# Placement of the per-iteration window search within the Vector engine's step of the GNN pipeline

A Trainium2 kernel in raw Bass, reviewed for correctness before it was run.

## The reference

~~~python
import numpy as np
import jax
import jax.numpy as jnp
def _softmax(x, axis=-1):
    return jax.nn.softmax(x, axis=axis)
def _gelu(x):
    return jax.nn.gelu(x, approximate=True)
def _silu(x):
    return jax.nn.silu(x)
def _sigmoid(x):
    return jax.nn.sigmoid(x)
def _layernorm(x, axis=-1, eps=1e-05):
    m = jnp.mean(x, axis=axis, keepdims=True)
    v = jnp.var(x, axis=axis, keepdims=True)
    return (x - m) / jnp.sqrt(v + eps)
def _scatter_add(tgt, idx, src, axis=0):
    return tgt.at[idx].add(src)
def _segment_sum(src, seg, n):
    return jax.ops.segment_sum(src, seg, n)
kernel_name = 'mk_gnn_resnorm_d1_gnn_r8_07de26'
def setup_inputs(seed: int=0):
    np.random.seed(seed)
    _w = jnp.asarray
    def _rec_inputs():
        import jax
        import jax.numpy as jnp
        _gk = jax.random.key(seed)
        x = -0.0005207 + 1.001 * jax.random.normal(jax.random.fold_in(_gk, 1), (12500, 64), jnp.float32)
        src = jax.random.randint(jax.random.fold_in(_gk, 2), (400000,), 0, 12500, jnp.int32)
        dst = jax.random.randint(jax.random.fold_in(_gk, 3), (400000,), 0, 12500, jnp.int32)
        _o = jnp.argsort(dst, stable=True)
        src = src[_o]
        dst = dst[_o]
        return (x, src, dst)
    x, src, dst = _rec_inputs()
    def _L0_gnn_setup():
        import jax, jax.numpy as jnp
        import numpy as np
        N_NODES = 4096
        DEG = 32
        IN_FEAT = 64
        HIDDEN = 64
        def _mab(x, y, in_w, in_b, out_w, out_b, ff_w, ff_b, y_mask=None):
            d = x.shape[-1]
            q = x @ in_w[:, :d] + in_b[:d]
            k = y @ in_w[:, d:2 * d] + in_b[d:2 * d]
            v = y @ in_w[:, 2 * d:] + in_b[2 * d:]
            s = jnp.einsum('bqd,bkd->bqk', q, k) / jnp.asarray(np.sqrt(d), x.dtype)
            if y_mask is not None:
                s = jnp.where(y_mask[:, None, :], s, -jnp.inf)
            a = jax.nn.softmax(s, axis=-1)
            o = jnp.einsum('bqk,bkd->bqd', a, v) @ out_w + out_b
            h = o + x
            return h + jax.nn.relu(h @ ff_w + ff_b)
        def _forward(x, w_lin, b_lin, enc_in_w, enc_in_b, enc_out_w, enc_out_b, enc_ff_w, enc_ff_b, pma_lin_w, pma_lin_b, pma_seed, pma_in_w, pma_in_b, pma_out_w, pma_out_b, pma_ff_w, pma_ff_b, dec_in_w, dec_in_b, dec_out_w, dec_out_b, dec_ff_w, dec_ff_b, edge_src, edge_dst, max_deg):
            n = x.shape[0]
            d = w_lin.shape[1]
            e = edge_src.shape[0]
            h = x @ w_lin + b_lin
            msg = h[edge_src]
            counts = jax.ops.segment_sum(jnp.ones((e,), jnp.int32), edge_dst, num_segments=n)
            starts = jnp.cumsum(counts) - counts
            pos = jnp.arange(e) - starts[edge_dst]
            dense = jnp.zeros((n, max_deg, d), h.dtype).at[edge_dst, pos].set(msg, mode='drop')
            mask = jnp.zeros((n, max_deg), bool).at[edge_dst, pos].set(True, mode='drop')
            xb = _mab(dense, dense, enc_in_w, enc_in_b, enc_out_w, enc_out_b, enc_ff_w, enc_ff_b, mask)
            xp = jax.nn.relu(xb @ pma_lin_w + pma_lin_b)
            seed = jnp.broadcast_to(pma_seed[None], (n, 1, d))
            p = _mab(seed, xp, pma_in_w, pma_in_b, pma_out_w, pma_out_b, pma_ff_w, pma_ff_b, mask)
            dd = _mab(p, p, dec_in_w, dec_in_b, dec_out_w, dec_out_b, dec_ff_w, dec_ff_b)
            out = jnp.nan_to_num(dd).reshape(n, d)
            return jax.nn.relu(out)
        key = jax.random.key(seed)
        ks = jax.random.split(key, 24)
        d = HIDDEN
        def w(k, shape):
            return jax.random.normal(k, shape, jnp.float32) * 0.05
        return {'x': jax.random.normal(ks[0], (N_NODES, IN_FEAT), jnp.float32), 'w_lin': w(ks[1], (IN_FEAT, d)), 'b_lin': w(ks[2], (d,)), 'enc_in_w': w(ks[3], (d, 3 * d)), 'enc_in_b': w(ks[4], (3 * d,)), 'enc_out_w': w(ks[5], (d, d)), 'enc_out_b': w(ks[6], (d,)), 'enc_ff_w': w(ks[7], (d, d)), 'enc_ff_b': w(ks[8], (d,)), 'pma_lin_w': w(ks[9], (d, d)), 'pma_lin_b': w(ks[10], (d,)), 'pma_seed': w(ks[11], (1, d)), 'pma_in_w': w(ks[12], (d, 3 * d)), 'pma_in_b': w(ks[13], (3 * d,)), 'pma_out_w': w(ks[14], (d, d)), 'pma_out_b': w(ks[15], (d,)), 'pma_ff_w': w(ks[16], (d, d)), 'pma_ff_b': w(ks[17], (d,)), 'dec_in_w': w(ks[18], (d, 3 * d)), 'dec_in_b': w(ks[19], (3 * d,)), 'dec_out_w': w(ks[20], (d, d)), 'dec_out_b': w(ks[21], (d,)), 'dec_ff_w': w(ks[22], (d, d)), 'dec_ff_b': w(ks[23], (d,)), 'edge_src': jax.random.randint(jax.random.fold_in(key, 99), (N_NODES * DEG,), 0, N_NODES), 'edge_dst': jnp.repeat(jnp.arange(N_NODES), DEG), 'max_deg': DEG}
    _L0_gnn_all = _L0_gnn_setup()
    _L0_gnn_in = {k: v for k, v in _L0_gnn_all.items() if k in ('w_lin', 'b_lin', 'enc_in_w', 'enc_in_b', 'enc_out_w', 'enc_out_b', 'enc_ff_w', 'enc_ff_b', 'pma_lin_w', 'pma_lin_b', 'pma_seed', 'pma_in_w', 'pma_in_b', 'pma_out_w', 'pma_out_b', 'pma_ff_w', 'pma_ff_b', 'dec_in_w', 'dec_in_b', 'dec_out_w', 'dec_out_b', 'dec_ff_w', 'dec_ff_b')}
    del _L0_gnn_all
    return {'x': x, 'src': src, 'dst': dst, 'L0_gnn_w_lin': _L0_gnn_in['w_lin'], 'L0_gnn_b_lin': _L0_gnn_in['b_lin'], 'L0_gnn_enc_in_w': _L0_gnn_in['enc_in_w'], 'L0_gnn_enc_in_b': _L0_gnn_in['enc_in_b'], 'L0_gnn_enc_out_w': _L0_gnn_in['enc_out_w'], 'L0_gnn_enc_out_b': _L0_gnn_in['enc_out_b'], 'L0_gnn_enc_ff_w': _L0_gnn_in['enc_ff_w'], 'L0_gnn_enc_ff_b': _L0_gnn_in['enc_ff_b'], 'L0_gnn_pma_lin_w': _L0_gnn_in['pma_lin_w'], 'L0_gnn_pma_lin_b': _L0_gnn_in['pma_lin_b'], 'L0_gnn_pma_seed': _L0_gnn_in['pma_seed'], 'L0_gnn_pma_in_w': _L0_gnn_in['pma_in_w'], 'L0_gnn_pma_in_b': _L0_gnn_in['pma_in_b'], 'L0_gnn_pma_out_w': _L0_gnn_in['pma_out_w'], 'L0_gnn_pma_out_b': _L0_gnn_in['pma_out_b'], 'L0_gnn_pma_ff_w': _L0_gnn_in['pma_ff_w'], 'L0_gnn_pma_ff_b': _L0_gnn_in['pma_ff_b'], 'L0_gnn_dec_in_w': _L0_gnn_in['dec_in_w'], 'L0_gnn_dec_in_b': _L0_gnn_in['dec_in_b'], 'L0_gnn_dec_out_w': _L0_gnn_in['dec_out_w'], 'L0_gnn_dec_out_b': _L0_gnn_in['dec_out_b'], 'L0_gnn_dec_ff_w': _L0_gnn_in['dec_ff_w'], 'L0_gnn_dec_ff_b': _L0_gnn_in['dec_ff_b']}
def reference(x, src, dst, L0_gnn_w_lin, L0_gnn_b_lin, L0_gnn_enc_in_w, L0_gnn_enc_in_b, L0_gnn_enc_out_w, L0_gnn_enc_out_b, L0_gnn_enc_ff_w, L0_gnn_enc_ff_b, L0_gnn_pma_lin_w, L0_gnn_pma_lin_b, L0_gnn_pma_seed, L0_gnn_pma_in_w, L0_gnn_pma_in_b, L0_gnn_pma_out_w, L0_gnn_pma_out_b, L0_gnn_pma_ff_w, L0_gnn_pma_ff_b, L0_gnn_dec_in_w, L0_gnn_dec_in_b, L0_gnn_dec_out_w, L0_gnn_dec_out_b, L0_gnn_dec_ff_w, L0_gnn_dec_ff_b):
    import jax
    import jax.numpy as jnp
    def _L0_gnn_ref(x, w_lin, b_lin, enc_in_w, enc_in_b, enc_out_w, enc_out_b, enc_ff_w, enc_ff_b, pma_lin_w, pma_lin_b, pma_seed, pma_in_w, pma_in_b, pma_out_w, pma_out_b, pma_ff_w, pma_ff_b, dec_in_w, dec_in_b, dec_out_w, dec_out_b, dec_ff_w, dec_ff_b, edge_src, edge_dst, max_deg):
        import jax, jax.numpy as jnp
        import numpy as np
        N_NODES = 4096
        DEG = 32
        IN_FEAT = 64
        HIDDEN = 64
        def _mab(x, y, in_w, in_b, out_w, out_b, ff_w, ff_b, y_mask=None):
            d = x.shape[-1]
            q = x @ in_w[:, :d] + in_b[:d]
            k = y @ in_w[:, d:2 * d] + in_b[d:2 * d]
            v = y @ in_w[:, 2 * d:] + in_b[2 * d:]
            s = jnp.einsum('bqd,bkd->bqk', q, k) / jnp.asarray(np.sqrt(d), x.dtype)
            if y_mask is not None:
                s = jnp.where(y_mask[:, None, :], s, -jnp.inf)
            a = jax.nn.softmax(s, axis=-1)
            o = jnp.einsum('bqk,bkd->bqd', a, v) @ out_w + out_b
            h = o + x
            return h + jax.nn.relu(h @ ff_w + ff_b)
        def _forward(x, w_lin, b_lin, enc_in_w, enc_in_b, enc_out_w, enc_out_b, enc_ff_w, enc_ff_b, pma_lin_w, pma_lin_b, pma_seed, pma_in_w, pma_in_b, pma_out_w, pma_out_b, pma_ff_w, pma_ff_b, dec_in_w, dec_in_b, dec_out_w, dec_out_b, dec_ff_w, dec_ff_b, edge_src, edge_dst, max_deg):
            n = x.shape[0]
            d = w_lin.shape[1]
            e = edge_src.shape[0]
            h = x @ w_lin + b_lin
            msg = h[edge_src]
            counts = jax.ops.segment_sum(jnp.ones((e,), jnp.int32), edge_dst, num_segments=n)
            starts = jnp.cumsum(counts) - counts
            pos = jnp.arange(e) - starts[edge_dst]
            dense = jnp.zeros((n, max_deg, d), h.dtype).at[edge_dst, pos].set(msg, mode='drop')
            mask = jnp.zeros((n, max_deg), bool).at[edge_dst, pos].set(True, mode='drop')
            xb = _mab(dense, dense, enc_in_w, enc_in_b, enc_out_w, enc_out_b, enc_ff_w, enc_ff_b, mask)
            xp = jax.nn.relu(xb @ pma_lin_w + pma_lin_b)
            seed = jnp.broadcast_to(pma_seed[None], (n, 1, d))
            p = _mab(seed, xp, pma_in_w, pma_in_b, pma_out_w, pma_out_b, pma_ff_w, pma_ff_b, mask)
            dd = _mab(p, p, dec_in_w, dec_in_b, dec_out_w, dec_out_b, dec_ff_w, dec_ff_b)
            out = jnp.nan_to_num(dd).reshape(n, d)
            return jax.nn.relu(out)
        return _forward(x, w_lin, b_lin, enc_in_w, enc_in_b, enc_out_w, enc_out_b, enc_ff_w, enc_ff_b, pma_lin_w, pma_lin_b, pma_seed, pma_in_w, pma_in_b, pma_out_w, pma_out_b, pma_ff_w, pma_ff_b, dec_in_w, dec_in_b, dec_out_w, dec_out_b, dec_ff_w, dec_ff_b, edge_src, edge_dst, max_deg)
    x = _layernorm(x + _L0_gnn_ref(x, L0_gnn_w_lin, L0_gnn_b_lin, L0_gnn_enc_in_w, L0_gnn_enc_in_b, L0_gnn_enc_out_w, L0_gnn_enc_out_b, L0_gnn_enc_ff_w, L0_gnn_enc_ff_b, L0_gnn_pma_lin_w, L0_gnn_pma_lin_b, L0_gnn_pma_seed, L0_gnn_pma_in_w, L0_gnn_pma_in_b, L0_gnn_pma_out_w, L0_gnn_pma_out_b, L0_gnn_pma_ff_w, L0_gnn_pma_ff_b, L0_gnn_dec_in_w, L0_gnn_dec_in_b, L0_gnn_dec_out_w, L0_gnn_dec_out_b, L0_gnn_dec_ff_w, L0_gnn_dec_ff_b, src, dst, 32), axis=-1)
    return x
_drawn_inputs = setup_inputs
def setup_inputs(seed=0):
    import zlib
    import numpy as np
    out = dict(_drawn_inputs(seed))
    spreads = {}
    factors = {'L0_gnn_w_lin': 8.0,
     'L0_gnn_b_lin': 8.0,
     'L0_gnn_enc_in_w': 8.0,
     'L0_gnn_enc_in_b': 8.0,
     'L0_gnn_enc_out_w': 8.0,
     'L0_gnn_enc_out_b': 8.0,
     'L0_gnn_enc_ff_w': 8.0,
     'L0_gnn_enc_ff_b': 21.806,
     'L0_gnn_pma_lin_w': 8.0,
     'L0_gnn_pma_lin_b': 61.632,
     'L0_gnn_pma_in_w': 5.657,
     'L0_gnn_pma_in_b': 3.52,
     'L0_gnn_pma_out_w': 3.57,
     'L0_gnn_pma_ff_w': 3.447,
     'L0_gnn_dec_in_w': 5.627,
     'L0_gnn_dec_in_b': 29.216,
     'L0_gnn_dec_out_w': 3.209,
     'L0_gnn_dec_ff_w': 3.044,
     'L0_gnn_pma_out_b': 8.0,
     'L0_gnn_pma_ff_b': 8.0,
     'L0_gnn_dec_out_b': 8.0,
     'L0_gnn_dec_ff_b': 8.0}
    for name, (base, spread) in spreads.items():
        noise = np.random.default_rng([zlib.crc32(name.encode()), seed]).standard_normal(out[name].shape)
        drawn = base * np.exp(spread * noise) if base else spread * noise
        out[name] = jnp.asarray(drawn.astype(out[name].dtype))
    for name, factor in factors.items():
        out[name] = (out[name] * factor).astype(out[name].dtype)
    return out
~~~

## The kernel before

This version passed the check below.

Parts that the change does not touch are left out, as marked.

~~~python
from contextlib import ExitStack
import concourse.bass as bass
from concourse import mybir
ALU = mybir.AluOpType
ACT = mybir.ActivationFunctionType
F32 = mybir.dt.float32
I32 = mybir.dt.int32
BF16 = mybir.dt.bfloat16
AX_X = mybir.AxisListType.X
P = 128
D = 64
DEG = 32
QUADS = P // DEG
OCT = 8
PAIRS = OCT // 2
OCTS_PER_IT = P // (QUADS * OCT)
RING = 8
MASKED = -3.0e38
FLT_MAX = 3.4028234663852886e38
EPS = 1e-5
SAMPLES = 1250
SAMPLE_TILES = 10
AHEAD = 2
L_Q = 1
L_SCORES = 2
L_SOFTMAX = 3
L_NORM = 4
L_ATTEND = 5
L_H2 = 6
L_FF = 6
L_PMA = 7
L_BACK = 8
L_MASK2 = 11
L_SEED = 12
L_SEED_T = 13
L_WEIGHTS = 14
L_POOL = 15
L_DEC1 = 16
L_DEC2 = 17
L_OUT = 18
L_Y = 19
class Step:
    def __init__(self, group, at, octets):
        self.group, self.at, self.looped, self.octets = group, at, not isinstance(group, int), octets
    def octet(self, lag):
        n = self.group * 8 + (self.at - lag)
        return n if self.looped else min(n, self.octets)
    def batch(self, lag):
        return self.group * 4 + (self.at - lag) // 2
    def iteration(self, lag):
        return self.group * 2 + (self.at - lag) // 4
    def round(self, lag):
        return self.group + (self.at - lag) // RING
    def slot(self, lag, n):
        return (self.at - lag) % n
    def has(self, lag):
        return self.looped or 0 <= self.at - lag < self.octets
    def has_batch(self, lag):
        return (self.at - lag) % 2 == 0 and (self.looped or 0 <= self.at - lag < self.octets)
    def has_iteration(self, lag):
        return (self.at - lag) % 4 == 0 and (self.looped or 0 <= self.at - lag < self.octets)
def wait(eng, sem, count):
    if isinstance(count, int) and count <= 0:
        return
    eng.wait_ge(sem, count)
def wait_apart(eng, sem, count, passed):
    if isinstance(count, int) and count <= 0:
        return
    eng.wait_ge(sem, count)
    if not isinstance(count, int):
        eng.sem_inc(passed, 1)
def gnn_kernel(nc, a, out):
    x, src, dst = a["x"], a["src"], a["dst"]
    w = {k[len("L0_gnn_"):]: v for k, v in a.items() if k.startswith("L0_gnn_")}
    N, E = x.shape[0], src.shape[0]
    ITS = -(-N // P)
    NPAD = ITS * P
    LAST = N - (ITS - 1) * P
    OCTETS = -(-N // (QUADS * OCT))
    STRIDE = E // SAMPLES
    WIN = STRIDE + DEG
    assert x.shape[1] == D and SAMPLES * STRIDE == E and STRIDE % DEG == 0 and WIN < 512 and ITS % 2 == 0
    SAMPLE_ROWS = SAMPLES // SAMPLE_TILES
    assert (SAMPLES - 1) // 16 * 16 == SAMPLES - 2
    BITS = 9
    def tiles_of(octet):
        if not isinstance(octet, int):
            return OCT
        return min(max(-(-N // QUADS) - octet * OCT, 0), OCT)
    LOOP_FROM = L_Y + 1
    GROUPS = (OCTETS - LOOP_FROM) // RING - 2
    LOOP_TO = LOOP_FROM + RING * GROUPS
    END = OCTETS + L_Y
    EARLY = (LOOP_TO - 1 - L_Y) // OCTS_PER_IT + 1
    NORM_PARTS = 7
    PARTS = [(EARLY * i // NORM_PARTS, EARLY * (i + 1) // NORM_PARTS) for i in range(NORM_PARTS)] + [(EARLY, ITS)]
    assert LOOP_TO + 1 + 2 * NORM_PARTS < END
    with ExitStack() as ctx:
        def sb(name, shape, dt=F32):
            return ctx.enter_context(nc.sbuf_tensor(name, shape, dt))
        def sem(name):
            return ctx.enter_context(nc.semaphore(name))
        win_table = nc.dram_tensor("win_table", (SAMPLES, 2 * WIN), I32).ap()
        gathered = sb("gathered", [P, RING, OCT * D])
        probs_diag = sb("probs_diag", [P, 2, 2 * OCT, P])
        qT = sb("qT", [P, 4, 512])
        avT = sb("avT", [P, 2, 512])
        xT = sb("xT", [P, RING, 512])
        h2 = sb("h2", [P, 2, 512])
        xb = sb("xb", [P, 2, 512])
        xp = sb("xp", [P, 2, 512])
        xp_rows = sb("xp_rows", [P, RING, 512])
        empty = sb("empty", [P, 512])
        consts = sb("consts", [P, 512])
# ... lines 115 to 126 left out
        share2 = sb("share2", [P, QUADS])
        weights2 = sb("weights2", [P, OCTS_PER_IT, OCT, QUADS])
        pool_part = sb("pool_part", [P, 512])
        pooled = sb("pooled", [P, D])
# ... lines 131 to 142 left out
        quad_of = sb("quad_of", [P, QUADS])
        tile_of = sb("tile_of", [P, OCT])
        iota_j = sb("iota_j", [P, DEG])
        iota_ji = sb("iota_ji", [P, DEG], I32)
# ... lines 147 to 165 left out
        COLS = ["b_lin", "ff_b", "pma_b", "seed", "bq2", "bk2", "bv2", "bo2", "bff2", "bv3", "bo3", "bff3",
# ... lines 167 to 186 left out
        ps = ctx.enter_context(nc.psum_tensor("ps", [P, 8, 512], F32))
        B_Q, B_HX, B_S, B_AV, B_FF, B_POOL, B_SEED = 0, 1, 2, 4, 5, 6, 7
# ... lines 189 to 218 left out
        counts_read = sem("counts_read")
        g_in = [sem(f"g_in{i}") for i in range(RING)]
        idx_ready = sem("idx_ready")
        q_ps = sem("q_ps")
# ... lines 223 to 276 left out
        def steps(eng, body):
            for t in range(LOOP_FROM):
                body(Step(0, t, OCTETS))
            with eng.Fori(0, GROUPS) as group:
                for k in range(RING):
                    body(Step(group, LOOP_FROM + k, OCTETS))
            for t in range(LOOP_TO, END + 1):
                body(Step(0, t, OCTETS))
        WEIGHT_LOADS = []
# ... lines 286 to 317 left out
        DIAG_LOADS = [(ff_diag[0:D, 0:D], w["enc_ff_w"]), (ff_diag[D:P, D:P], w["enc_ff_w"]),
                      (pma_diag[0:D, 0:D], w["pma_lin_w"]), (pma_diag[D:P, D:P], w["pma_lin_w"]),
                      (lin_diag[0:D, 0:D], w["w_lin"]), (lin_diag[D:P, D:P], w["w_lin"])]
        ALL_WEIGHTS = 16 * (len(WEIGHT_LOADS) + len(DIAG_LOADS))
        POOL_CONSTS = 3
        ROWS_PER_PART = 14
        ROW_PARTS = ITS // ROWS_PER_PART
# ... lines 325 to 359 left out
        ROWS_LOADED = 16 * (ROW_PARTS + 1)
        @block.gpsimd
        def _(pool):
# ... lines 363 to 378 left out
            def step(s):
                if not s.has(0):
                    return
                if s.has_iteration(-6) and (s.looped or s.at >= 2):
                    u = s.iteration(-6)
                    wait_apart(pool, idx_ready, u - 1, pool_passed)
                    gather_windows(u, s.slot(-6, RING) // OCTS_PER_IT,
                                   lambda sem_, count_: wait_apart(pool, sem_, count_, pool_passed))
                wait_apart(pool, av_ps, s.octet(RING - 1), pool_passed)
                if s.has_iteration(0):
                    wait_apart(pool, idx_ready, s.iteration(0) + 1, pool_passed)
                first = s.slot(0, RING) * OCT
                for t in range(tiles_of(s.octet(0))):
                    pool.indirect_dma_start(
                        out=gathered[:, s.slot(0, RING), t * D:(t + 1) * D], out_offset=None, in_=x,
                        in_offset=bass.IndirectOffsetOnAxis(
                            ap=idx[:, first // DEG, first % DEG + t:first % DEG + t + 1], axis=0),
                    ).then_inc(g_in[s.slot(0, RING)], 16)
            steps(pool, step)
        @block.tensor
        def _(pe):
# ... lines 400 to 436 left out
            def step(s):
                if s.has(0):
                    wait(pe, x_sb, s.octet(0))
                    landed = tiles_of(s.octet(0))
                    if landed:
                        pe.wait_ge(g_in[s.slot(0, RING)], s.round(0) * (16 * OCT) + 16 * landed)
                    for p in range(PAIRS):
                        mm = pe.transpose(ps[:, B_Q, p * P:(p + 1) * P],
                                          gathered[:, s.slot(0, RING), p * P:(p + 1) * P], ident[:, :])
                    mm.then_inc(x_ps, 1)
                if s.has(L_Q):
# ... lines 448 to 451 left out
                    wait(pe, x_sb, s.octet(L_Q - 1))
                    pe.matmul(ps[:, B_HX, :], q_diag[:, :], xT[:, s.slot(L_Q, RING), :], start=True, stop=True
                              ).then_inc(q_ps, 1)
                if s.has(L_PMA):
                    wait(pe, xb_sb, s.octet(L_PMA - 1))
                    pe.matmul(ps[:, B_FF, :], pma_diag[:, :], xb[:, s.slot(L_PMA, 2), :], start=True, stop=True
                              ).then_inc(pma_ps, 1)
                if s.has_iteration(L_DEC1):
                    fin_op(s, L_DEC1, pooled_ok, ps_fin[0:D, :], pooled, ident)
                if s.has_iteration(L_DEC2):
                    fin_op(s, L_DEC2, hid1_ok, ps_fin[0:D, :], mats["p_ff"], hid1)
                if s.has_iteration(L_OUT):
                    fin_op(s, L_OUT, hid2_ok, ps_fin[0:D, :], mats["d_ff"], hid2)
                if s.has_iteration(L_WEIGHTS):
                    wait(pe, p2_norm, s.iteration(L_WEIGHTS) + 1)
                    pe.transpose(ps_seedT, scores2[:, :], ident[:, :]).then_inc(seedT_ps, 1)
                if s.has(L_ATTEND):
# ... lines 469 to 471 left out
                    for p in range(PAIRS):
                        for h in range(2):
                            lo = (2 * p + h) * D
                            mm = pe.matmul(ps[D * h:D * h + D, B_AV, p * P:(p + 1) * P],
                                           gathered[:, s.slot(L_ATTEND, RING), lo:lo + D],
                                           probs_diag[:, s.slot(L_ATTEND, 4) // 2,
                                                      OCT * h + PAIRS * s.slot(L_ATTEND, 2) + p, :],
                                           start=True, stop=True)
                    mm.then_inc(av_ps, 1)
                if s.has_batch(L_SCORES):
                    wait(pe, p_norm, s.batch(L_SCORES))
                    wait_apart(pe, q_sb, s.octet(L_SCORES - 2), pe_passed)
                    if s.has_iteration(L_SCORES):
                        m = s.iteration(L_SCORES)
                        wait_apart(pe, count_ok, m + 1, pe_passed)
                        par = s.slot(L_SCORES, RING) // OCTS_PER_IT
                        pe.matmul(ps_counts[:, 0:QUADS], fold, count_quad[:, par, :], start=True, stop=True)
                        pe.matmul(ps_counts[:, QUADS:QUADS + 1], pool_perm, count[:, par, :], start=True, stop=True)
                    for par in range(2):
                        for p in range(PAIRS):
                            for q in range(QUADS):
                                for h in range(2):
                                    lo = p * P + DEG * q
                                    hi = D * h
                                    mm = pe.matmul(
                                        ps[DEG * q:DEG * q + DEG, B_S + h,
                                           (PAIRS * par + p) * DEG:(PAIRS * par + p + 1) * DEG],
                                        qT[hi:hi + D, s.slot(L_SCORES - par, 4), lo:lo + DEG],
                                        xT[hi:hi + D, s.slot(L_SCORES - par, RING), lo:lo + DEG],
                                        start=True, stop=True)
                    mm.then_inc(s_ps, 1)
                if s.has_iteration(L_POOL):
                    wait(pe, weights2_ok, s.iteration(L_POOL) + 1)
                    wait(pe, y_ok, s.iteration(L_POOL))
                    wait(pe, back_sb, s.octet(L_POOL - OCTS_PER_IT))
                    for c in range(OCTS_PER_IT):
                        mm = pe.matmul(ps[DEG * c:DEG * c + DEG, B_POOL, :],
                                       weights2[:, c].rearrange("p t a -> p (t a)"),
                                       xp_rows[:, (s.slot(L_POOL, RING) + c) % RING, :], start=True, stop=True)
                    mm.then_inc(pool_ps, 1)
                if s.has(L_FF):
# ... lines 513 to 516 left out
                if s.has(L_ATTEND):
                    wait(pe, av_sb, s.octet(L_ATTEND - 1))
                    pe.matmul(ps[:, B_AV, :], lin_diag[:, :], xT[:, s.slot(L_ATTEND, RING), :], start=True, stop=False)
                    pe.matmul(ps[:, B_AV, :], vo_diag[:, :], avT[:, s.slot(L_ATTEND, 2), :], start=False, stop=True
                              ).then_inc(vo_ps, 1)
                if s.has_iteration(L_DEC1):
                    fin_op(s, L_DEC1, pooledT_ok, ps_fin[0:D, :], mats["wvo2"], pooledT)
                if s.has_iteration(L_DEC2):
                    fin_op(s, L_DEC2, pvec_ok, ps_fin[0:D, :], mats["wvo3"], pvec)
                if s.has_iteration(L_OUT):
                    if s.has_iteration(L_WEIGHTS):
                        wait(pe, weights2_ok, s.iteration(L_WEIGHTS) + 1)
                    fin_op(s, L_OUT, decr_ok, ps_fin[:, 0:D], decr, ident)
                if s.has(L_BACK):
# ... lines 531 to 538 left out
                    mm.then_inc(back_ps, 1)
                    c = s.slot(L_BACK, OCTS_PER_IT)
                    if c == 0:
                        wait(pe, s2_sb, s.iteration(L_BACK))
                    for p in range(PAIRS):
                        mm = pe.matmul(ps_seed[DEG * c:DEG * c + DEG, :], seed_u[:, 6 - 2 * p:38 - 2 * p],
                                       xp[:, s.slot(L_BACK, 2), p * P:(p + 1) * P],
                                       start=(p == 0), stop=(p == PAIRS - 1))
                    mm.then_inc(seed_ps, 1)
            def fin_op(s, lag, ready, out_, lhs, rhs):
                wait_apart(pe, ready, s.iteration(lag) + 1, pe_passed)
                if rhs is ident:
                    mm = pe.transpose(out_, lhs[:, :], rhs[0:lhs.shape[0], 0:lhs.shape[0]])
# ... lines 552 to 556 left out
        def _(act):
# ... lines 558 to 564 left out
            def step(s):
                if s.has(0):
                    act.wait_ge(x_ps, s.octet(-1))
                    wait(act, vo_ps, s.octet(RING - 1))
                    copy(xT[:, s.slot(0, RING), :], ps[:, B_Q, :]).then_inc(x_sb, 1)
                if s.has(L_Q):
                    act.wait_ge(q_ps, s.octet(L_Q - 1))
                    wait(act, s_ps, s.batch(L_Q + 4) + 1)
                    nc.scalar.activation(qT[:, s.slot(L_Q, 4), :], ps[:, B_HX, :], ACT.Identity, bias=c_("q_b", P)
                                         ).then_inc(q_sb, 1)
                if s.has_iteration(L_DEC2):
                    wait(act, fin_ps, s.iteration(L_DEC2) * 6 + 2)
                    nc.scalar.activation(hid1[:, :], ps_fin[0:D, :], ACT.Identity, bias=c_("b1")).then_inc(hid1_ok, 1)
                if s.has_iteration(L_OUT):
                    wait(act, fin_ps, s.iteration(L_OUT) * 6 + 4)
                    nc.scalar.activation(hid2[:, :], ps_fin[0:D, :], ACT.Identity, bias=c_("b3")).then_inc(hid2_ok, 1)
                if s.has_iteration(L_SEED_T):
                    wait(act, s2_diff, s.iteration(L_SEED_T) + 1)
                    nc.scalar.activation(scores2[:, :], scores2[:, :], ACT.Exp).then_inc(p2_exp, 1)
                if s.has(L_PMA):
# ... lines 585 to 592 left out
                if s.has_batch(L_SOFTMAX):
                    wait(act, s_diff, s.batch(L_SOFTMAX) + 1)
                    nc.scalar.activation(ps_scores, ps_scores, ACT.Exp).then_inc(p_exp, 1)
                if s.has_iteration(L_DEC1):
                    wait(act, fin_ps, s.iteration(L_DEC1) * 6 + 1)
                    copy(pooledT[:, :], ps_fin[0:D, :]).then_inc(pooledT_ok, 1)
                if s.has(L_BACK):
                    act.wait_ge(back_ps, s.octet(L_BACK - 1))
                    wait(act, pool_ps, s.iteration(L_BACK) - 1)
                    copy(xp_rows[:, s.slot(L_BACK, RING), :], ps[:, B_HX, :]).then_inc(back_sb, 1)
                if not s.looped and s.at == LOOP_TO + 2:
                    deviation(0, EARLY, 1)
            def deviation(lo, hi, n):
# ... lines 606 to 611 left out
        def _(dve):
            V = nc.vector
# ... lines 614 to 648 left out
            def rows_of(u, h):
# ... lines 650 to 652 left out
                V.tensor_scalar(win_idx[:, h:h + 1], win_row[:, h:h + 1], -1.0, None, ALU.add
                                ).then_inc(win_idx_ready, 1)
            def search(u, h, rounds):
                dve.wait_ge(win_in[h], rounds * 16 + 16)
                dst_win = windows[:, h, 0:WIN]
# ... lines 658 to 682 left out
            def mark(ins):
                marked[0] += 1
                ins.then_inc(prep, 1)
                dve.wait_ge(prep, marked[0])
            V.tensor_reduce(fold.rearrange("p (c r) -> p c r", c=QUADS)[:, :, 0:OCT],
                            ident[:, :].rearrange("p (q c r) -> p c r q", q=QUADS, c=QUADS), AX_X, ALU.add)
            V.tensor_copy(pool_perm.rearrange("p (b a) -> p b a", a=QUADS),
                          ident[:, :].rearrange("p (a b) -> p b a", a=QUADS))
            link(V.tensor_reduce(quad_of[:, :], ident[:, :].rearrange("p (a j) -> p a j", j=DEG), AX_X, ALU.add))
            V.tensor_reduce(tile_of[:, :], ident[:, :].rearrange("p (c t a) -> p t c a", c=QUADS, t=OCT),
                            mybir.AxisListType.XY, ALU.add)
            V.tensor_copy(ps_iota, iota_j[:, :])
            dve.wait_ge(w_in, ALL_WEIGHTS)
            dve.wait_ge(prep_pe, 7)
            for t in (wo2[:, 0, :], wo2[:, 1, :]):
                V.tensor_copy(t, mats["enc_out"][:, :])
            V.tensor_copy(wlinT, ps[0:D, 3, 0:D])
            for i in range(2):
                V.tensor_copy(wkT2[:, i, :], ps[0:D, 3, D:2 * D])
                V.tensor_copy(wv23[:, i, :], ps[0:D, 3, (2 + i) * D:(3 + i) * D])
            V.tensor_tensor(c_("bq1"), ps[0:D, 4, 1:2], c_("bq1"), ALU.add)
            V.tensor_tensor(c_("bv1"), ps[0:D, 4, 2:3], c_("bv1"), ALU.add)
            link(V.tensor_scalar(c_("qs"), ps[0:D, 4, 0:1], c_("bq2"), D ** -0.5, ALU.add, ALU.mult))
            mark(V.tensor_copy(wide.rearrange("p a b -> p (a b)"), c_("qs").broadcast_to((D, P))))
            search(0, 0, 0)
            rows_of(AHEAD, 0)
            dve.wait_ge(prep_pe, 10)
            for i in range(2):
                V.tensor_copy(wqT2[:, i, :], ps[0:D, 5, 0:D])
                V.tensor_copy(wkT2_[:, i, :], ps[0:D, 5, D:2 * D])
                last = V.tensor_copy(wvT2[:, i, :], ps[0:D, 5, 2 * D:3 * D])
            mark(last)
            search(1, 1, 0)
            dve.wait_ge(prep_pe, 20)
            V.tensor_tensor(c_("bo1", P), c_("b_lin", P), c_("bo1", P), ALU.add).then_inc(dve_chain, 1)
            chained[0] += 1
            V.tensor_scalar(q_diag[0:D, 0:D], ps[0:D, 6, 0:D], D ** -0.5, None, ALU.mult)
            V.tensor_scalar(q_diag[D:P, D:P], ps[D:P, 6, 0:D], D ** -0.5, None, ALU.mult)
            V.tensor_scalar(c_("q_b", P), ps[:, 6, D:D + 1], D ** -0.5, None, ALU.mult)
            V.tensor_copy(vo_diag[0:D, 0:D], ps[0:D, 6, 2 * D:3 * D])
            V.tensor_copy(vo_diag[D:P, D:P], ps[D:P, 6, 2 * D:3 * D])
            V.tensor_copy(seed_u[0:D, 6:7], ps[0:D, 6, 3 * D + 1:3 * D + 2])
            V.tensor_copy(seed_u[D:P, 7:8], ps[D:P, 6, 3 * D + 1:3 * D + 2])
            V.tensor_copy(c_("c2", P), ps[:, 6, 3 * D + 2:3 * D + 3])
            V.tensor_tensor(c_("b3"), ps[0:D, 7, 2 * D + 1:2 * D + 2], c_("bo3"), ALU.add)
            link(V.tensor_tensor(c_("b1"), ps[0:D, 7, 2 * D:2 * D + 1], c_("bo2"), ALU.add))
            V.tensor_tensor(c_("bo1", P), ps[:, 6, 3 * D:3 * D + 1], c_("bo1", P), ALU.add)
            link(V.tensor_tensor(c_("b1"), c_("b1"), c_("seed"), ALU.add))
            for t, n in ((ff_diag, P), (mats["p_ff"], D), (mats["d_ff"], D)):
                V.tensor_tensor(t[:, :], t[:, :], ident[0:n, 0:n], ALU.add)
            V.tensor_copy(mats["wvo2"][:, :], ps[0:D, 7, 0:D])
            mark(V.tensor_tensor(mats["wvo3"][:, :], ps[0:D, 7, D:2 * D], ident[0:D, 0:D], ALU.add))
            def by_slot(ap):
                return ap.rearrange("p (t j) -> p t j", j=DEG)
            iota_slots = iota_j[:, :].unsqueeze(1).broadcast_to((P, 2, DEG))
            def step(s):
                if s.has(L_H2):
                    wait(dve, vo_ps, s.octet(L_H2 - 1))
                    wait(dve, ff_ps, s.octet(L_H2 + 1))
                    V.tensor_scalar(h2[:, s.slot(L_H2, 2), :], ps[:, B_AV, :], c_("bo1", P), None, ALU.add
                                    ).then_inc(h2_sb, 1)
                if s.has_batch(L_SOFTMAX):
                    n = s.batch(L_SOFTMAX)
                    dve.wait_ge(s_ps, n + 1)
                    V.tensor_tensor(
                        empty[:, :].rearrange("p (h t j) -> p h t j", h=2, j=DEG),
                        ps_iota.unsqueeze(1).unsqueeze(1).broadcast_to((P, 2, OCT, DEG)),
                        count_slot[:, s.slot(L_SOFTMAX, RING) // OCTS_PER_IT,
                                   s.slot(L_SOFTMAX, 4) // 2 * 16:s.slot(L_SOFTMAX, 4) // 2 * 16 + 16].rearrange("p (t h) -> p h t", h=2).unsqueeze(3).broadcast_to(
                            (P, 2, OCT, DEG)), ALU.is_ge).then_inc(mask_ok, 1)
                    if s.has_iteration(L_SOFTMAX):
                        m = s.iteration(L_SOFTMAX)
                        V.tensor_copy(count_seed[:, bass.ds(m, 1), :].rearrange("p m a -> p (m a)"), ps_counts[:, 0:QUADS])
                        V.tensor_scalar(nonempty[:, bass.ds(m, 1)], ps_counts[:, QUADS:QUADS + 1], 0.0, None, ALU.is_gt
                                        ).then_inc(counts_read, 1)
                    dve.wait_ge(mask_ok, n + 1)
                    V.scalar_tensor_tensor(ps_scores, empty[:, :].rearrange("p (h n) -> p h n", h=2), MASKED, ps_scores,
                                           ALU.mult, ALU.add).then_inc(s_sb, 1)
                if s.has_iteration(L_Y):
                    y_rows(s)
                if s.has_iteration(L_SEED):
                    m = s.iteration(L_SEED)
                    dve.wait_ge(m2_ok, m + 1)
                    dve.wait_ge(seed_ps, s.octet(L_SEED - 4))
                    wait(dve, seedT_ps, m)
                    V.scalar_tensor_tensor(scores2[:, :], ps_seed, c_("c2", P), empty2[:, :], ALU.add, ALU.add
                                           ).then_inc(s2_sb, 1)
                if s.has_batch(L_SOFTMAX):
                    n = s.batch(L_SOFTMAX)
                    dve.wait_ge(s_sb, n + 1)
                    V.tensor_reduce(top[:, :].rearrange("p (h t) -> p h t", h=2), ps_slots, AX_X, ALU.max
                                    ).then_inc(s_top, 1)
                if s.has_batch(L_NORM):
                    pr = probs[:, s.slot(L_NORM, 4) // 2, :]
                    n = s.batch(L_NORM)
                    dve.wait_ge(p_exp, n + 1)
                    V.tensor_reduce(total[:, :].rearrange("p (h t) -> p h t", h=2), ps_slots, AX_X, ALU.add
                                    ).then_inc(p_sum, 1)
                if s.has_batch(L_SOFTMAX):
                    dve.wait_ge(s_top, n + 1)
                    V.tensor_tensor(ps_slots, ps_slots,
                                    top[:, :].rearrange("p (h t) -> p h t", h=2).unsqueeze(3).broadcast_to(
                                        (P, 2, OCT, DEG)), ALU.subtract).then_inc(s_diff, 1)
                if s.has_batch(L_NORM):
                    dve.wait_ge(p_sum, n + 1)
                    V.reciprocal(share[:, :], total[:, :]).then_inc(p_share, 1)
                if s.has_batch(L_NORM):
                    dve.wait_ge(p_share, n + 1)
                    V.tensor_tensor(pr.rearrange("p (h t j) -> p h t j", h=2, j=DEG), ps_slots,
                                    share[:, :].rearrange("p (h t) -> p h t", h=2).unsqueeze(3).broadcast_to(
                                        (P, 2, OCT, DEG)), ALU.mult).then_inc(p_norm, 1)
                    dve.wait_ge(p_norm, n + 1)
                    wait(dve, av_ps, s.octet(L_NORM + 2))
                    to_diagonal(s, pr, 0, QUADS // 2)
                if s.has_iteration(L_DEC2):
                    m = s.iteration(L_DEC2)
                    wait(dve, fin_ps, m * 6 + 3)
                    V.scalar_tensor_tensor(pvec[:, :], ps_fin[0:D, :], c_("bff2"), hid1[:, :], ALU.add, ALU.max
                                           ).then_inc(pvec_ok, 1)
                if s.has_iteration(L_OUT):
                    out_rows(s)
                if s.has_iteration(L_WEIGHTS):
                    wait(dve, seedT_ps, s.iteration(L_WEIGHTS) + 1)
                    wait(dve, pool_ps, s.iteration(L_WEIGHTS))
                    V.tensor_tensor(
                        weights2[:, :, :, :],
                        ps_seedT.rearrange("p (c t) -> p c t", c=OCTS_PER_IT)[:, :, 0:OCT].unsqueeze(3).broadcast_to(
                            (P, OCTS_PER_IT, OCT, QUADS)),
                        quad_of[:, :].unsqueeze(1).unsqueeze(1).broadcast_to((P, OCTS_PER_IT, OCT, QUADS)),
                        ALU.mult).then_inc(weights2_ok, 1)
                part = -1 if s.looped else s.at - (LOOP_TO + 1)
                if part == 0:
                    moments(0, EARLY, 0)
                part = part // 2 - 1 if part % 2 == 0 and part // 2 <= NORM_PARTS else -1
                if part >= 0:
                    norm_shift(part)
                if s.has(L_FF):
                    wait(dve, ff_ps, s.octet(L_FF - 1))
                    wait(dve, pma_ps, s.octet(L_FF + 1))
                    V.scalar_tensor_tensor(xb[:, s.slot(L_FF, 2), :], ps[:, B_FF, :], c_("ff_b", P),
                                           h2[:, s.slot(L_FF, 2), :], ALU.add, ALU.max).then_inc(xb_sb, 1)
                if part >= 0:
                    norm_scale(part)
                if s.has_batch(L_NORM):
                    to_diagonal(s, pr, QUADS // 2, QUADS)
                if s.has_iteration(L_MASK2):
                    m = s.iteration(L_MASK2)
                    wait(dve, s2_sb, m)
                    dve.wait_ge(counts_read, m + 1)
                    V.tensor_tensor(empty2[:, :].rearrange("p (a j) -> p a j", j=DEG),
                                    iota_j[:, :].unsqueeze(1).broadcast_to((P, QUADS, DEG)),
                                    count_seed[:, bass.ds(m, 1), :].rearrange("p m a -> p (m a)").unsqueeze(2)
                                    .broadcast_to((P, QUADS, DEG)), ALU.is_ge).then_inc(m2_cmp, 1)
                    dve.wait_ge(m2_cmp, m + 1)
                    V.tensor_scalar(empty2[:, :], empty2[:, :], MASKED, None, ALU.mult).then_inc(m2_ok, 1)
                if s.has_iteration(L_SEED):
                    m = s.iteration(L_SEED)
                    dve.wait_ge(s2_sb, m + 1)
                    V.tensor_reduce(top2[:, :], by_slot(scores2[:, :]), AX_X, ALU.max).then_inc(s2_top, 1)
                    dve.wait_ge(s2_top, m + 1)
                    V.tensor_tensor(by_slot(scores2[:, :]), by_slot(scores2[:, :]),
                                    top2[:, :].unsqueeze(2).broadcast_to((P, QUADS, DEG)), ALU.subtract
                                    ).then_inc(s2_diff, 1)
                if s.has_iteration(L_SEED_T):
                    m = s.iteration(L_SEED_T)
                    dve.wait_ge(p2_exp, m + 1)
                    V.tensor_reduce(total2[:, :], by_slot(scores2[:, :]), AX_X, ALU.add).then_inc(p2_sum, 1)
                    dve.wait_ge(p2_sum, m + 1)
                    V.reciprocal(share2[:, :], total2[:, :]).then_inc(p2_share, 1)
                    dve.wait_ge(p2_share, m + 1)
                    V.tensor_tensor(by_slot(scores2[:, :]), by_slot(scores2[:, :]),
                                    share2[:, :].unsqueeze(2).broadcast_to((P, QUADS, DEG)), ALU.mult
                                    ).then_inc(p2_norm, 1)
                if s.has_iteration(L_POOL):
                    m = s.iteration(L_POOL)
                    dve.wait_ge(pool_ps, m + 1)
                    V.tensor_tensor(pool_part[:, :].rearrange("p (t d) -> p t d", d=D),
                                    ps[:, B_POOL, :].rearrange("p (t d) -> p t d", d=D),
                                    tile_of[:, :].unsqueeze(2).broadcast_to((P, OCT, D)), ALU.mult
                                    ).then_inc(pool_own, 1)
                    dve.wait_ge(pool_own, m + 1)
                    wait(dve, fin_ps, m * 6 - 5 if s.looped or m > 0 else 0)
                    V.tensor_reduce(pooled[:, :], pool_part[:, :].rearrange("p (t d) -> p d t", d=D), AX_X, ALU.add
                                    ).then_inc(pooled_ok, 1)
                if s.has_iteration(-3) and (s.looped or s.at >= 5):
                    for lag in (5, 4, 3, 2):
                        dve.wait_ge(g_in[s.slot(lag, RING)], s.round(lag) * (16 * OCT) + 16 * OCT)
                    h = s.slot(-3, RING) // OCTS_PER_IT
                    search(s.iteration(-3), h, s.round(-3))
                if s.has_iteration(-10) and (s.looped or s.at >= 2):
                    rows_of(s.iteration(-10), s.slot(-10, RING) // OCTS_PER_IT)
            def to_diagonal(s, pr, first, last):
                for q in range(first, last):
                    lo = DEG * q
                    V.transpose(probs_diag[lo:lo + DEG, s.slot(L_NORM, 4) // 2, :, lo:lo + DEG],
                                pr[lo:lo + DEG, :].rearrange("p (t j) -> p t j", j=DEG)).then_inc(p_diag, 1)
            def out_rows(s):
                m = s.iteration(L_OUT)
                if s.has_iteration(L_WEIGHTS):
                    dve.wait_ge(seedT_ps, s.iteration(L_WEIGHTS) + 1)
                dve.wait_ge(fin_ps, m * 6 + 5)
                V.scalar_tensor_tensor(dec[:, :], ps_fin[0:D, :], c_("bff3"), hid2[:, :], ALU.add, ALU.max
                                       ).then_inc(dec_ok, 1)
                dve.wait_ge(dec_ok, m + 1)
                V.tensor_scalar(decr[:, :], dec[:, :], 0.0, FLT_MAX, ALU.max, ALU.min).then_inc(decr_ok, 1)
            def y_rows(s):
                if s.at == L_Y:
                    dve.wait_ge(rows_in, ROWS_LOADED)
                m = s.iteration(L_Y)
                dve.wait_ge(fin_ps, m * 6 + 6)
                row = rows[:, bass.ds(m, 1), :].rearrange("p m d -> p (m d)")
                V.scalar_tensor_tensor(row, ps_fin[:, 0:D], nonempty[:, bass.ds(m, 1)], row, ALU.mult, ALU.add
                                       ).then_inc(y_ok, 1)
                dve.wait_ge(y_ok, m + 1)
                V.bn_stats(stats[:, bass.ds(m, 1), :].rearrange("p m n -> p (m n)"), row).then_inc(stats_ok, 1)
            def moments(lo, hi, before):
                dve.wait_ge(stats_ok, hi)
                mean, half, var = (lnv[:, i, lo:hi] for i in range(3))
                done = 5 * before
                V.tensor_tensor(mean, stats[:, lo:hi, 1], stats[:, lo:hi, 4], ALU.add).then_inc(ln_ok, 1)
                V.tensor_tensor(half, stats[:, lo:hi, 1], stats[:, lo:hi, 4], ALU.subtract).then_inc(ln_ok, 1)
                V.tensor_tensor(var, stats[:, lo:hi, 2], stats[:, lo:hi, 5], ALU.add).then_inc(ln_ok, 1)
                dve.wait_ge(ln_ok, done + 3)
                V.scalar_tensor_tensor(half, half, D / 4.0, half, ALU.mult, ALU.mult).then_inc(ln_ok, 1)
                V.tensor_scalar(mean, mean, 0.5, None, ALU.mult)
                dve.wait_ge(ln_ok, done + 4)
                link(V.tensor_tensor(var, var, half, ALU.add))
                V.tensor_scalar(var, var, 1.0 / D, None, ALU.mult).then_inc(ln_ok, 1)
            def by_row(part, i):
                lo, hi = PARTS[part]
                return lnv[:, i, lo:hi].unsqueeze(2).broadcast_to((P, hi - lo, D))
            def norm_shift(part):
                lo, hi = PARTS[part]
                if lo in (0, EARLY):
                    first, last = (0, EARLY) if lo == 0 else (EARLY, ITS)
                    dve.wait_ge(ln_std, 1 if lo == 0 else 2)
                    V.reciprocal(lnv[:, 4, first:last], lnv[:, 3, first:last]).then_inc(ln_inv, 1)
                V.tensor_tensor(rows[:, lo:hi, :], rows[:, lo:hi, :], by_row(part, 0), ALU.subtract
                                ).then_inc(ln_shifted, 1)
# ... lines 922 to 930 left out
_OUT = (12500, 64)
def kernel(**inputs):
# ... lines 933 to 937 left out
    for name, value in inputs.items():
        arr = np.ascontiguousarray(value)
        arrays[f"in_{name}"] = arr
        args[name] = nc.dram_tensor(f"in_{name}", arr.shape, mybir.dt.from_np(arr.dtype), kind="ExternalInput").ap()
    out = nc.dram_tensor("out_rows", _OUT, F32, kind="ExternalOutput").ap()
# ... lines 943 to 946 left out
~~~

## The change

The change runs the window search for a coming iteration as the first work of the Vector engine's step instead of nearly the last. The search yields the gather indices and neighbour counts, so finishing it earlier lets `idx_ready` fire sooner and the GpSimd queue start the next indirect gathers earlier. The waits on `g_in` move with the search, so an index slot is still rewritten only after the gathers that read it have landed. The arithmetic is unchanged.

~~~diff
--- before.py
+++ after.py
@@ -735,8 +735,13 @@
             def by_slot(ap):
                 return ap.rearrange("p (t j) -> p t j", j=DEG)
             iota_slots = iota_j[:, :].unsqueeze(1).broadcast_to((P, 2, DEG))
             def step(s):
+                if s.has_iteration(-3) and (s.looped or s.at >= 5):
+                    for lag in (5, 4, 3, 2):
+                        dve.wait_ge(g_in[s.slot(lag, RING)], s.round(lag) * (16 * OCT) + 16 * OCT)
+                    h = s.slot(-3, RING) // OCTS_PER_IT
+                    search(s.iteration(-3), h, s.round(-3))
                 if s.has(L_H2):
                     wait(dve, vo_ps, s.octet(L_H2 - 1))
                     wait(dve, ff_ps, s.octet(L_H2 + 1))
                     V.tensor_scalar(h2[:, s.slot(L_H2, 2), :], ps[:, B_AV, :], c_("bo1", P), None, ALU.add
@@ -863,13 +868,8 @@
                     dve.wait_ge(pool_own, m + 1)
                     wait(dve, fin_ps, m * 6 - 5 if s.looped or m > 0 else 0)
                     V.tensor_reduce(pooled[:, :], pool_part[:, :].rearrange("p (t d) -> p d t", d=D), AX_X, ALU.add
                                     ).then_inc(pooled_ok, 1)
-                if s.has_iteration(-3) and (s.looped or s.at >= 5):
-                    for lag in (5, 4, 3, 2):
-                        dve.wait_ge(g_in[s.slot(lag, RING)], s.round(lag) * (16 * OCT) + 16 * OCT)
-                    h = s.slot(-3, RING) // OCTS_PER_IT
-                    search(s.iteration(-3), h, s.round(-3))
                 if s.has_iteration(-10) and (s.looped or s.at >= 2):
                     rows_of(s.iteration(-10), s.slot(-10, RING) // OCTS_PER_IT)
             def to_diagonal(s, pr, first, last):
                 for q in range(first, last):
~~~

## The check

The check is the build for the chip, then a run in the instruction-level simulator with its race detector on. The run must end, and the outputs must be finite and agree with the reference within bounds. The ways it can end:

A. it passes
B. a data race: two accesses to the same memory (SBUF, PSUM or DRAM) that nothing orders, a PSUM bank conflict among them
C. a semaphore race: a wait that different increments can meet, or an increment or clear that is not ordered with a wait and can change what the wait sees
D. deadlock or hang: instructions wait on each other for ever, whether the build finds the cycle, the simulator stops, or the run times out
E. NaN or inf turns up in an output or on the way
F. wrong values: finite, but they differ from the reference by more than the check allows
G. a read of memory that was never written or still holds another tile's data, or an access out of bounds
H. the build refuses the kernel: no space, an operand or instruction that the hardware rules do not allow, or a check of the builder such as low-precision accumulation
I. the chip stops the program with an error

## The review, before the run

The moved block runs when `s.has_iteration(-3)`, so at steps `at = 4k+1`. It handles iteration `u = k+1` in slot `h = s.slot(-3, RING) // OCTS_PER_IT`, which is `(k+1) % 2`. The body of `search` is left out. Its per-iteration products must be `idx`, `count`, `count_quad` and `count_slot`, since no visible step code on any engine writes them.

**`idx`: safe.** The slot was last used by iteration k-1, octets 4k-4 to 4k-1. The waits over lags 5, 4, 3, 2 name exactly those octets, and they moved with the block.

**Deadlock: none found.**
- The latest gather awaited is octet 4k-1. It needs `av_ps >= 4k-8`, which rests on attend work of step 4k-4.
- It also needs `idx_ready >= k`, from the search at step 4k-7.
- The window load for u = k+1 is issued at GpSimd step 4k-2, behind `idx_ready >= k`.
- None of these needs Vector work of step 4k+1. Pulling the waits forward can stall the step but closes no cycle.

**`count`, `count_quad`: safe.** PE reads iteration k-1's slot at step 4k-2, before that batch's `s_ps` increment. Vector waits for that increment at step 4k-1, before the new search. `count_seed` and `nonempty` are indexed by `m` and are filled at step 4k-1 from PSUM.

**`count_slot`: the place that deserves the least trust.** The mask comparison in the `L_SOFTMAX` block reads `count_slot[:, s.slot(L_SOFTMAX, RING) // OCTS_PER_IT, ...]`. The index can only be 0 or 1, so the buffer is double-buffered by iteration parity. `has_batch(L_SOFTMAX)` holds at odd steps, so it holds at 4k+1 too, the step of the search. There n = 2k-1, the second batch of iteration k-1 (octets 4k-2 and 4k-1).

| at | search u | h | softmax octets | iteration | slot read |
|---|---|---|---|---|---|
| 5 | 2 | 0 | 2, 3 | 0 | 0 |
| 9 | 3 | 1 | 6, 7 | 1 | 1 |
| 21 | 6 | 0 | 18, 19 | 4 | 0 |

The slots agree every time. Before the change, the search came after this read, and `dve.wait_ge(mask_ok, n + 1)` stood between them. The placement was tight but correct. Now the search replaces iteration k-1's counts with those of iteration k+1, and the mask for 16:32 of that slot is then built from them. No wait can repair this, because Vector program order itself is reversed.

The first batch of each iteration is read at step 4k-1 and stays right. The second is masked by the degrees of nodes 256 places further on, wherever a search ran in that step. That is nearly half of all nodes.

**Size of the effect.** Degrees average 400000 / 12500 = 32 and vary by several, so many nodes below 32 get a different key count. Either real neighbours are dropped or rows beyond the node's own edges are admitted. The encoder weights are scaled by 8, so the scores are large and the softmax is sharp. Losing or gaining the winning key replaces the attended row. The second mask uses `count_seed` and stays right, so it does not hide an error inside real query rows. Layer norm will not remove it either.

**NaN or unwritten reads.** A wrong positive count still leaves unmasked keys, and the gathered rows are finite. The subtraction of the row maximum stays in place. The outputs should be finite.

**Race detector.** The new read follows the search's write on the same engine. Between them stand the wait on `s_ps` and, from step 9 on, the h2 work with its waits on `vo_ps` and `ff_ps`. The `s_ps` value awaited, 2k, does not depend on `count_ok` for iteration k+1. If `count_slot` is the last thing the search writes, with no self-wait behind it, the detector could report this pair first. If the counts are written before the chain that ends in `idx`, later self-waits cover it and only the values are wrong.

**Semaphores and build.** Increment totals per trip are unchanged and their order on Vector between search and `rows_of` is kept. Shapes and operands are the same.

A 4%, B 27%, C 2%, D 3%, E 2%, F 60%, G 1%, H 1%, I 0%

Forecast: F

## The result

The version gave wrong values.

~~~text
output 0 (12500, 64): relative error 2.486e-01 (under 2e-2 is asked for); farthest at (10334, 23): 4.636697292327881 for -0.35261601209640503
~~~

## Why

**The fault.** The moved block runs `search(s.iteration(-3), h, s.round(-3))` at the top of the Vector engine's `step`. It now precedes the mask comparison of the `L_SOFTMAX` block in the same step, which reads `count_slot[:, s.slot(L_SOFTMAX, RING) // OCTS_PER_IT, ...`. The body of `search` is left out. That it fills `count_slot` is inferred, because no visible step code on any engine does.

**The slots.** `OCTS_PER_IT` is 128 / (4 · 8) = 4. The search runs at steps 4k+1, with u = k+1 and h = ((4k+4) % 8) // 4 = (k+1) % 2. The softmax batch at that step covers octets 4k-2 and 4k-1, the second half of iteration k-1. Its slot is ((4k-2) % 8) // 4 = (k-1) % 2, the same one. With only two slots, the search replaces the counts of iteration k-1 just before their last read. In the old order the read and `dve.wait_ge(mask_ok, n + 1)` came first.

**The reach.** Searches run in this way for u = 2 to 97, the last at step 385, so iterations 0 to 95 lose their second-half counts. That half is columns 16:32 of the slot. If rows fill octets in order, as `tiles_of` suggests, it is rows 64 to 127 of each 128. This makes 96 · 64 = 6144 of 12500 rows, each masked by the degree of the row 256 further on; for the last 44 of them (rows 12244 to 12287) that row lies past row 12499, in the padding, and the count it gets is not shown. A row changes only if the two degrees, cut at 32, differ, because `ALU.is_ge` compares against 32 positions.

**The message.** The farthest element is in row 10334. 10334 // 32 = 322, which is octet 2 of iteration 80. Octets 322 and 323 form the softmax batch of step 325, and the search there is u = 82, in slot 0, the slot of iteration 80. The row thus lies in the predicted half and would have been masked by the degree of row 10590. One row is weak support, since about half of all rows lie in that half. The values are finite because the gathered rows are finite and the row maximum is still subtracted. How large the error becomes cannot be worked out from the code shown.

**Why no other report came first.** Reversed program order on one engine is not a race if the new write is ordered before the read. No race was reported, which fits self-waits inside `search`, but those lines are left out. The `g_in` waits moved with the block and still cover the octets whose `idx` slot is rewritten. They have nothing to do with the fault.

**Repair.** None is shown. Putting the block back after the `pooled` reduction restores the earlier version, which passed. To keep part of the earlier start, the block could go after the first `L_SOFTMAX` block, past `dve.wait_ge(mask_ok, n + 1)` (not run). A third `count_slot` slot, with its index changed on the writing and reading sides, would also remove the reuse (not run); a trip of the `Fori` loop covers two iterations, so that index would have to depend on `group` and could not be a constant of the loop body. An added wait at the top of the step cannot help: the read that must come first stands later in the same instruction stream.

**Not settled.** The exact lines of `search` that write the counts, and whether every wrong row comes from this one buffer, are not shown.

## On a chip

The same wrong masks should arise on a chip, silently, because the overwrite precedes the read in the Vector engine's own program. This rests on the code and on the Trainium skill's page "PSUM — Partial Sum Buffer", which states that the VectorE queue is strict FIFO. FIFO order alone does not make a write visible: the Trainium skill's page "VectorE: DVE Perf Modes" reports stale reads between two consecutive Vector instructions with no semaphore, and none with one instruction between them. Here the `h2` instruction stands between from step 9 on; whether self-waits inside `search` also do is not shown. No chip run is shown.

## The review in hindsight

The review forecast F and named `count_slot` as the least trusted place. The deciding step was computing both slot indices at the same step, "The slots agree every time", and then noting that "Vector program order itself is reversed", so no semaphore could repair it.

It kept 27% for a race because the tail of `search` is left out, and said on which ordering of writes that would turn; the result went the other way.

One point was loose. It said that "nearly half of all nodes" are masked by other nodes' degrees, and did not state outright that two degrees of 32 or more give the same mask, though it went on to speak of nodes below 32. That does not affect the forecast.

## What to carry to other kernels

When a producer block is moved earlier within one engine's step, list every buffer it writes and find the last read of the old contents, on any engine, the same step included. Compute both slot indices for the same step with real numbers; a parity-indexed buffer can be read for the last time in the very step that refills it. Carrying the block's own waits along protects only what those waits cover, here the gathers' index reads; a read that was protected by standing earlier in the stream, here with the wait on `mask_ok` behind it, loses that protection and can give finite wrong values with no race report.
